# A change to a kernel

A Trainium2 kernel in Tile. Each change is traced through the code before it is run; then its result is given, and at the end why.

## The inputs

From the reference program:

~~~python
kernel_name = 'mk_recurrent_d1_jaxref_r4_6f8e87'
~~~

The reference program's inputs, by name, type and shape:

~~~text
L0_attn_x: float32 [4, 512, 512]
L0_attn_w_qkv: float32 [512, 1536]
L0_attn_w_out: float32 [512, 512]
L0_attn_q_gamma: float32 [32]
L0_attn_k_gamma: float32 [32]
L0_ffn_wq_gate: int32 [1408, 512]
L0_ffn_s_gate: float32 [1408]
L0_ffn_wq_up: int32 [1408, 512]
L0_ffn_s_up: float32 [1408]
L0_ffn_wq_down: int32 [512, 1408]
L0_ffn_s_down: float32 [512]
~~~

## The kernel

This version passes the check below.

~~~python
from contextlib import ExitStack
import numpy as np
import concourse.bass as bass
import concourse.tile as tile
from concourse import mybir
from concourse.bass import ts
from concourse.masks import make_identity
from concourse._compat import with_exitstack
F32 = mybir.dt.float32
F32R = mybir.dt.float32r
U32 = mybir.dt.uint32
I32 = mybir.dt.int32
AF = mybir.ActivationFunctionType
ALU = mybir.AluOpType
AX = mybir.AxisListType
PSUM = bass.MemoryType.PSUM
P = 128
B, N, D = 4, 512, 512
NH, HD = 16, 32
HID = 1408
NT = N // P
NC = D // P
NF = HID // P
HPG = P // HD
LN_EPS = 1e-5
RMS_EPS = 1e-6
THETA = 10000.0
ZERO_POINT = 128.0
BIG = 1e30
EXACT_MAX = 4096.0
def rope_table():
    exponent = np.arange(0, HD, 2, dtype=np.float32) / np.float32(HD)
    inv_freq = np.float32(1.0) / np.float32(THETA) ** exponent
    freqs = np.arange(N, dtype=np.float32)[:, None] * inv_freq[None, :]
    emb = np.concatenate((freqs, freqs), axis=-1)
    sign = np.where(np.arange(HD) < HD // 2, -1.0, 1.0).astype(np.float32)
    k = np.stack((np.cos(emb), np.sin(emb) * sign), axis=1)
    q = k * np.float32(-1.0 / np.sqrt(HD))
    return np.ascontiguousarray(np.stack((q, k), axis=1).astype(np.float32))
@with_exitstack
def interleaved(
    ctx: ExitStack,
    tc: tile.TileContext,
    x: bass.AP,
    w_qkv: bass.AP,
    w_out: bass.AP,
    q_gamma: bass.AP,
    k_gamma: bass.AP,
    wq_gate: bass.AP,
    s_gate: bass.AP,
    wq_up: bass.AP,
    s_up: bass.AP,
    wq_down: bass.AP,
    s_down: bass.AP,
    rope: bass.AP,
    out: bass.AP,
    wide: bass.AP,
):
    nc = tc.nc
    xf = x.rearrange("b t d -> (b t) d")
    of = out.rearrange("b t d -> (b t) d")
    const = ctx.enter_context(tc.tile_pool(name="const", bufs=1))
    seq = ctx.enter_context(tc.tile_pool(name="seq", bufs=1))
    two = ctx.enter_context(tc.tile_pool(name="two", bufs=2))
    xp = ctx.enter_context(tc.tile_pool(name="xp", bufs=NT))
    pp = ctx.enter_context(tc.tile_pool(name="pp", bufs=6))
    ptp = ctx.enter_context(tc.tile_pool(name="ptp", bufs=4))
    qp = ctx.enter_context(tc.tile_pool(name="qp", bufs=NT))
    tp_ = ctx.enter_context(tc.tile_pool(name="tmp", bufs=3))
    wk = ctx.enter_context(tc.tile_pool(name="wk", bufs=3))
    small = ctx.enter_context(tc.tile_pool(name="small", bufs=4))
    ps_a = ctx.enter_context(tc.tile_pool(name="ps_a", bufs=4, space=PSUM))
    ps_t = ctx.enter_context(tc.tile_pool(name="ps_t", bufs=2, space=PSUM))
    ps_v = ctx.enter_context(tc.tile_pool(name="ps_v", bufs=1, space=PSUM))
    ps_d = ctx.enter_context(tc.tile_pool(name="ps_d", bufs=1, space=PSUM))
    ctx.enter_context(tc.manual_schedule())
    def work(name):
        return wk.tile([P, N], F32, tag="wk", name=name)
    def bank_a(name):
        return ps_a.tile([P, 512], F32, tag="a", name=name)
    def bank_t(name):
        return ps_t.tile([P, 512], F32, tag="t", name=name)
    def heads(a):
        return a.rearrange("p (h d) -> p h d", d=HD)
    def copy(scalar, dst, src):
        if scalar:
            nc.scalar.copy(dst, src)
        else:
            nc.vector.tensor_copy(dst, src)
    x_tiles = {}
    def load_x(b, t):
        xt = xp.tile([P, D], F32, tag="x", name=f"x_{b}_{t}")
        nc.sync.dma_start(xt, xf[ts(b * NT + t, P), :])
        x_tiles[b, t] = xt
    half = HD // 2
    first = NF - 3 * (NC - 1)
    chunks = [list(range(first))] + [list(range(first + 3 * g, first + 3 * g + 3)) for g in range(NC - 1)]
    FC = 3
    ident = const.tile([P, P], F32, name="ident")
    make_identity(nc, ident)
    for t in range(NT):
        load_x(0, t)
    gam = work("gam")[:, 0 : 4 * HD].rearrange("p (a c d) -> p a c d", a=2, c=2)
    for i, g in enumerate((q_gamma, k_gamma)):
        nc.scalar.dma_start(gam[:, i, 0, :], g.partition_broadcast(P))
    tab = const.tile([P, NT, 2, 2, HD], F32, name="tab")
    nc.scalar.dma_start(tab, rope.rearrange("(t p) a c d -> p t a c d", p=P))
    wqkv = const.tile([P, NC, 3, NC, P], F32, name="wqkv")
    def load_wqkv(groups):
        for c in range(NC):
            nc.sync.dma_start(
                wqkv[:, c, :, groups, :],
                w_qkv[ts(c, P), :].rearrange("p (i g d) -> p i g d", i=3, g=NC)[:, :, groups, :],
            )
    load_wqkv(slice(0, 1))
    mask = const.tile([P, N], F32, name="mask")
    nc.gpsimd.memset(mask, 0.0)
    nc.gpsimd.affine_select(
        out=mask,
        in_=mask,
        compare_op=ALU.is_ge,
        fill=BIG,
        base=N - P,
        pattern=[[-1, N]],
        channel_multiplier=1,
    )
    wout = const.tile([P, NC, D], F32, name="wout")
    wgT = const.tile([P, NC, HID], F32R, name="wgT")
    wuT = const.tile([P, NC, HID], F32R, name="wuT")
    wdT = const.tile([P, NF, D], F32R, name="wdT")
    scales = const.tile([P, 2 * NF], F32, name="scales")
    def load_scales():
        srow = work("srow")
        at = 0
        for s in (s_gate, s_up):
            n = s.shape[0] // P
            nc.sync.dma_start(srow[at : at + n, 0:P], s.rearrange("(c p) -> c p", p=P))
            at += n
        return srow, at
    sdown = const.tile([P, D], F32, name="sdown")
    def prepare_scales(srow, at):
        tp = bank_t("sps")
        nc.tensor.transpose(tp[:, 0:at], srow[0:at, 0:P], ident[0:at, 0:at])
        nc.vector.tensor_copy(scales, tp[:, 0:at])
    def prepare_table():
        for lo, hi in ((0, half), (half, 0)):
            nc.vector.tensor_copy(gam[:, :, 1, lo : lo + half], gam[:, :, 0, hi : hi + half])
        tab_f = tab.rearrange("p t a c d -> p t (a c d)")
        gam_f = gam.rearrange("p a c d -> p (a c d)")
        nc.vector.tensor_tensor(
            tab_f, tab_f, gam_f.unsqueeze(1).to_broadcast([P, NT, 4 * HD]), ALU.mult
        )
    def preparations():
        down = 0
        for fs in chunks:
            for f in fs:
                for name, src, dst in (("g", wq_gate, wgT), ("u", wq_up, wuT)):
                    yield src[ts(f, P), :], NC, dst[:, :, ts(f, P)], f"{name}_{f}"
            while down <= fs[-1]:
                n = min(4, NF - down)
                for m in range(NC):
                    yield (
                        wq_down[ts(m, P), down * P : (down + n) * P],
                        n,
                        wdT[:, down : down + n, ts(m, P)],
                        f"d_{m}_{down}",
                    )
                down += n
    todo = list(preparations())
    n_prep = len(todo)
    largest = const.tile([P, n_prep], F32, name="largest")
    loaded, ready = [], []
    def load_weights(pool=xp, tag="x"):
        if todo:
            src, k, dst, name = todo.pop(0)
            raw = pool.tile([P, N], F32, tag=tag, name=f"w_{name}")[:, : k * P]
            nc.sync.dma_start(raw.bitcast(U32), src.bitcast(U32))
            loaded.append((raw, k, dst, name))
    def convert_weights():
        raw, k, dst, name = loaded.pop(0)
        nc.scalar.copy(raw, raw.bitcast(U32))
        ready.append((raw, k, dst, name))
    prepared = [0]
    def turn_weights():
        raw, k, dst, name = ready.pop(0)
        tp = bank_t(f"wt_{name}")
        for c in range(k):
            nc.tensor.transpose(tp[:, ts(c, P)], raw[:, ts(c, P)], ident)
        i = prepared[0]
        prepared[0] += 1
        nc.vector.tensor_scalar(
            dst,
            tp[:, : k * P].rearrange("p (c r) -> p c r", r=P),
            -ZERO_POINT,
            None,
            ALU.add,
            ALU.max,
            accum_out=largest[:, i : i + 1],
        )
    def weights(n):
        for _ in range(n):
            if ready:
                turn_weights()
        while loaded and len(ready) < 2:
            convert_weights()
        while todo and len(ready) + len(loaded) < NT:
            load_weights()
    def find_wide():
        assert prepared[0] == n_prep
        row = small.tile([P, 1], F32, tag="row", name="largest_row")
        nc.vector.tensor_reduce(row, largest, AX.X, ALU.max)
        tp = bank_t("largest_t")
        nc.tensor.transpose(tp[0:1, 0:P], row, ident)
        nc.vector.tensor_reduce(row[0:1, :], tp[0:1, 0:P], AX.X, ALU.max)
        nc.vector.tensor_single_scalar(wide, row[0:1, :], EXACT_MAX, ALU.is_gt)
    qT = seq.tile([P, N], F32, name="qT")
    kT = seq.tile([P, N], F32, name="kT")
    oT = seq.tile([P, NC, N], F32, name="oT")
    xnT = seq.tile([P, NC, N], F32, name="xnT")
    xh = seq.tile([P, NC, N], F32R, name="xh")
    xl = seq.tile([P, NC, N], F32R, name="xl")
    acc = seq.tile([P, NT, D], F32, name="acc")
    h = seq.tile([P, FC, 2, N], F32R, name="h")
    minus_half = const.tile([P, 2 * HPG], F32, name="minus_half")
    nc.gpsimd.memset(minus_half, -0.5)
    def inverse_root(dst, a, eps):
        nc.gpsimd.tensor_scalar_add(dst, a, eps)
        nc.gpsimd.tensor_tensor(dst, dst, minus_half[:, : dst.shape[-1]], ALU.pow)
    class Norm:
        def __init__(self, b):
            self.b = b
            self.mv = small.tile([P, NT, 2], F32, tag="mv", name=f"mv_{b}")
            self.rstd = small.tile([P, NT], F32, tag="ln_rstd", name=f"ln_rstd_{b}")
        def stats(self, t):
            st = small.tile([P, nc.vector.BN_STATS_DIM], F32, tag="st", name=f"st_{self.b}_{t}")
            nc.vector.bn_stats(st, x_tiles[self.b, t])
            nc.vector.bn_aggr(self.mv[:, t, :], st)
        def roots(self, ts_):
            inverse_root(self.rstd[:, ts_], self.mv[:, ts_, 1], LN_EPS)
        def apply(self, t):
            xt = x_tiles[self.b, t]
            nc.vector.tensor_scalar(
                xt, xt, self.mv[:, t, 0:1], self.rstd[:, t : t + 1], ALU.subtract, ALU.mult
            )
        def turn(self, t):
            tp = bank_t(f"xnt_{self.b}_{t}")
            for c in range(NC):
                nc.tensor.transpose(tp[:, ts(c, P)], x_tiles[self.b, t][:, ts(c, P)], ident)
            tp3 = tp.rearrange("p (c r) -> p c r", r=P)
            cols = ts(t, P)
            nc.scalar.copy(xnT[:, :, cols], tp3)
            nc.scalar.copy(xh[:, :, cols], tp3)
        def low(self, t):
            cols = ts(t, P)
            nc.gpsimd.tensor_tensor(
                xl[:, :, cols], xnT[:, :, cols], xh[:, :, cols].bitcast(F32), ALU.subtract
            )
    class Projection:
        def __init__(self, b, g):
            self.b, self.g = b, g
            self.v = two.tile([P, NT, P], F32, tag="v", name=f"v_{b}_{g}")
            self.banks, self.qk = {}, {}
        def product(self, t):
            bank = bank_a(f"qkv_{self.b}_{self.g}_{t}")[:, : 3 * P]
            for c in range(NC):
                nc.tensor.matmul(
                    bank.rearrange("p (i d) -> p i d", i=3),
                    lhsT=xnT[:, c, ts(t, P)],
                    rhs=wqkv[:, c, :, self.g, :],
                    start=(c == 0),
                    stop=(c == NC - 1),
                )
            self.banks[t] = bank
        def rotate(self, t):
            bank = self.banks[t]
            name = f"{self.b}_{self.g}_{t}"
            sq = tp_.tile([P, 2 * P], F32, tag="tmp", name=f"sq_{name}")
            nc.scalar.activation(sq, bank[:, : 2 * P], AF.Square)
            nc.scalar.copy(self.v[:, t, :], bank[:, 2 * P :])
            qk = qp.tile([P, 2 * P], F32, tag="qk", name=f"qk_{name}")
            qs = tp_.tile([P, 2 * P], F32, tag="tmp", name=f"qs_{name}")
            def four(a):
                return a.rearrange("p (i h d) -> p i h d", i=2, d=HD)
            def table(k, cols):
                a = tab[:, t, :, k, cols]
                return a.unsqueeze(2).to_broadcast([P, 2, HPG, a.shape[-1]])
            bank4 = four(bank[:, : 2 * P])
            nc.vector.tensor_tensor(four(qk), bank4, table(0, slice(0, HD)), ALU.mult)
            for lo, hi in ((0, half), (half, 0)):
                lo, hi = slice(lo, lo + half), slice(hi, hi + half)
                nc.vector.tensor_tensor(
                    four(qs)[:, :, :, lo], bank4[:, :, :, hi], table(1, lo), ALU.mult
                )
            ss = small.tile([P, 2 * HPG], F32, tag="ss", name=f"ss_{name}")
            nc.vector.tensor_reduce(ss, heads(sq), AX.X, ALU.add)
            nc.gpsimd.tensor_tensor(qk, qk, qs, ALU.add)
            inverse_root(ss, ss, HD * RMS_EPS)
            nc.gpsimd.tensor_tensor(
                heads(qk), heads(qk), ss.unsqueeze(2).to_broadcast([P, 2 * HPG, HD]), ALU.mult
            )
            self.qk[t] = qk
        def turn(self):
            for i, dst in enumerate((qT, kT)):
                tp = bank_t(f"qkt{i}_{self.b}_{self.g}")
                for t in range(NT):
                    nc.tensor.transpose(tp[:, ts(t, P)], self.qk[t][:, ts(i, P)], ident)
                copy(i == 0, dst, tp)
    class Step:
        def __init__(self, b, g, t, v, sums, pv):
            self.b, self.g, self.t, self.v, self.sums, self.pv = b, g, t, v, sums, pv
            self.keys = (t + 1) * P
            self.id = f"{b}_{g}_{t}"
            self.per = min(HPG, N // self.keys)
            self.rooms, self.probs, self.turned = [], [], []
        def scores(self):
            self.banks = []
            for j in range(HPG):
                bank = bank_a(f"sc_{self.id}_{j}")
                rows = slice(j * HD, (j + 1) * HD)
                nc.tensor.matmul(
                    bank[:, : self.keys],
                    lhsT=qT[rows, ts(self.t, P)],
                    rhs=kT[rows, : self.keys],
                    start=True,
                    stop=True,
                )
                self.banks.append(bank)
            self.least = small.tile([P, HPG], F32, tag="least", name=f"least_{self.id}")
        def probabilities(self, *js):
            for j in js:
                i = j % self.per
                if i == 0:
                    self.rooms.append(pp.tile([P, N], F32, tag="pr", name=f"pr_{self.id}_{j}"))
                pr = self.rooms[-1][:, i * self.keys : (i + 1) * self.keys]
                least = self.least[:, j : j + 1]
                nc.vector.tensor_tensor_reduce(
                    out=pr,
                    in0=self.banks[j][:, : self.keys],
                    in1=mask[:, N - self.keys :],
                    scale=float(HD),
                    scalar=3.0e38,
                    op0=ALU.add,
                    op1=ALU.min,
                    accum_out=least,
                )
                nc.scalar.activation(
                    pr,
                    pr,
                    AF.Exp,
                    bias=least,
                    scale=-1.0,
                    accum_out=self.sums[:, self.t, j : j + 1],
                )
                self.probs.append(pr)
        def turn(self, n, scalar):
            tp = bank_t(f"pt_{self.id}_{n}")
            pT = ptp.tile([P, N], F32, tag="pT", name=f"pT_{self.id}_{n}")
            for i in range(self.per):
                for k in range(self.t + 1):
                    nc.tensor.transpose(
                        tp[:, ts(i * (self.t + 1) + k, P)],
                        self.probs[n * self.per + i][:, ts(k, P)],
                        ident,
                    )
            used = self.per * self.keys
            copy(scalar, pT[:, :used], tp[:, :used])
            self.turned += [pT[:, i * self.keys : (i + 1) * self.keys] for i in range(self.per)]
        def values(self):
            for k in range(self.t + 1):
                for j in range(HPG):
                    nc.tensor.matmul(
                        self.pv[j * HD : (j + 1) * HD, ts(self.t, P)],
                        lhsT=self.v[:, k, ts(j, HD)],
                        rhs=self.turned[j][:, ts(k, P)],
                        start=(k == 0),
                        stop=(k == self.t),
                    )
        def spread_sums(self):
            nc.vector.reciprocal(self.sums, self.sums)
            self.spread = work(f"spread_{self.id}")
            nc.gpsimd.tensor_copy(
                heads(self.spread),
                self.sums.rearrange("p t j -> p (t j)")
                .unsqueeze(2)
                .to_broadcast([P, NT * HPG, HD]),
            )
        def turn_sums(self):
            tp = bank_t(f"rt_{self.id}")
            for t in range(NT):
                nc.tensor.transpose(tp[:, ts(t, P)], self.spread[:, ts(t, P)], ident)
            self.rT = work(f"rT_{self.id}")
            nc.scalar.copy(self.rT, tp)
        def divide(self):
            nc.vector.tensor_tensor(oT[:, self.g, :], self.pv, self.rT, ALU.mult)
    def steps(b, g, v):
        sums = small.tile([P, NT, HPG], F32, tag="sums", name=f"sums_{b}_{g}")
        pv = ps_v.tile([P, N], F32, tag="pv", name=f"pv_{b}_{g}")
        return [Step(b, g, t, v, sums, pv) for t in range(NT)]
    def hidden(b, f, i):
        bank = bank_a(f"h{i}_{b}_{f}")
        w = (wgT, wuT)[i]
        for c in range(NC):
            for a in (xh, xl):
                nc.tensor.matmul(
                    bank,
                    lhsT=w[:, c, ts(f, P)],
                    rhs=a[:, c, :],
                    start=(c == 0 and a is xh),
                    stop=(c == NC - 1 and a is xl),
                )
        return bank
    def gate(b, f, bank):
        sil = work(f"sil_{b}_{f}")
        nc.scalar.activation(sil, bank, AF.Silu, scale=scales[:, f : f + 1])
        return sil
    def gated(sil, f, bank, to):
        up = scales[:, NF + f : NF + f + 1]
        nc.vector.scalar_tensor_tensor(sil, bank, up, sil, ALU.mult, ALU.mult)
        nc.scalar.copy(to[:, 0, :], sil)
        nc.gpsimd.tensor_tensor(to[:, 1, :], sil, to[:, 0, :].bitcast(F32), ALU.subtract)
    def contract(b, g, t):
        bank = ps_d.tile([P, D], F32, tag="dn", name=f"dn_{b}_{g}_{t}")
        fs = chunks[g]
        for i, f in enumerate(fs):
            for a in range(2):
                nc.tensor.matmul(
                    bank,
                    lhsT=h[:, i, a, ts(t, P)],
                    rhs=wdT[:, f, :],
                    start=(i == 0 and a == 0),
                    stop=(f == fs[-1] and a == 1),
                )
        def add():
            at = acc[:, t, :]
            if g == 0:
                nc.vector.tensor_copy(at, bank)
            else:
                nc.vector.tensor_tensor(at, bank, at, ALU.add)
            if g == NC - 1:
                nc.gpsimd.tensor_tensor(at, at, sdown, ALU.mult)
        return add
    class Result:
        def __init__(self, b):
            self.b, self.gates, self.x = b, [], {}
        def gate(self):
            for t in range(NT):
                o = xp.tile([P, D], F32, tag="x", name=f"o_{self.b}_{t}")
                nc.scalar.activation(o, acc[:, t, :], AF.Silu)
                self.gates.append(o)
        def load(self, t):
            self.x[t] = work(f"xr_{self.b}_{t}")
            nc.sync.dma_start(self.x[t], xf[ts(self.b * NT + t, P), :])
        def project(self, t):
            self.bank = bank_a(f"so_{self.b}_{t}")
            for g in range(NC):
                nc.tensor.matmul(
                    self.bank,
                    lhsT=oT[:, g, ts(t, P)],
                    rhs=wout[:, g, :],
                    start=(g == 0),
                    stop=(g == NC - 1),
                )
        def store(self, t):
            o = self.gates[t]
            nc.vector.tensor_tensor(o, self.bank, o, ALU.mult)
            nc.gpsimd.tensor_tensor(o, o, self.x[t], ALU.add)
            nc.sync.dma_start(of[ts(self.b * NT + t, P), :], o)
    def hidden_window(b, g, last, fresh, result):
        if result is not None:
            result.gate()
        def drain(i):
            if last is not None:
                last.turn(i, scalar=False)
                last.turn(i + 1, scalar=True)
        fills = [
            lambda: drain(0),
            lambda: drain(2),
            lambda: (last.spread_sums() if last is not None else None, fresh.turn()),
        ]
        for i, f in enumerate(chunks[g]):
            bank = hidden(b, f, 0)
            sil = gate(b, f, bank)
            if fills:
                fills.pop(0)()
            bank = hidden(b, f, 1)
            gated(sil, f, bank, h[:, i])
            if fills:
                fills.pop(0)()
            if b == 0:
                weights(2)
        if last is not None:
            last.turn_sums()
            last.values()
    def attention_window(b, g, last, s, fresh, norm, stats, result):
        def turned(t):
            if norm is not None:
                norm.turn(t)
                norm.low(t)
        def project(t):
            if fresh is not None:
                fresh.product(t)
        def rotate(t):
            if fresh is not None:
                fresh.rotate(t)
            if stats is not None:
                if t < 2:
                    stats.stats(2 * t)
                    stats.stats(2 * t + 1)
                else:
                    if t == 2:
                        stats.roots(slice(0, NT))
                    stats.apply(2 * t - 4)
                    stats.apply(2 * t - 3)
        def beside(t):
            if b == 0:
                weights(2)
            if result is not None:
                result.project(t)
                result.store(t)
        s[0].scores()
        s[0].probabilities(0, 1, 2, 3)
        add = contract(b, g, 0)
        turned(0)
        s[1].scores()
        add()
        s[1].probabilities(0, 1, 2, 3)
        if last is not None:
            last.divide()
        add = contract(b, g, 1)
        s[0].turn(0, scalar=False)
        project(0)
        add()
        s[0].values()
        rotate(0)
        turned(1)
        beside(0)
        add = contract(b, g, 2)
        s[2].scores()
        add()
        s[2].probabilities(0, 1, 2, 3)
        s[1].turn(0, scalar=True)
        s[1].turn(1, scalar=False)
        project(1)
        s[1].values()
        rotate(1)
        turned(2)
        beside(1)
        add = contract(b, g, 3)
        s[3].scores()
        add()
        s[3].probabilities(0, 1)
        s[2].turn(0, scalar=True)
        s[3].probabilities(2)
        s[2].turn(1, scalar=False)
        s[3].probabilities(3)
        project(2)
        s[2].turn(2, scalar=True)
        s[2].turn(3, scalar=False)
        rotate(2)
        turned(3)
        beside(2)
        project(3)
        s[2].values()
        rotate(3)
        beside(3)
    units = [(b, g) for b in range(B) for g in range(NC)]
    def prologue():
        norm, fresh = Norm(0), Projection(0, 0)
        for _ in range(6):
            load_weights(pp, "pr")
        scales_in = load_scales()
        load_wqkv(slice(1, NC))
        nc.sync.dma_start(sdown, s_down.partition_broadcast(P))
        for t in range(NT):
            norm.stats(t)
            norm.roots(slice(t, t + 1))
            if t:
                norm.apply(t - 1)
                norm.turn(t - 1)
        norm.apply(NT - 1)
        norm.turn(NT - 1)
        prepare_table()
        for t in range(NT):
            norm.low(t)
        fresh.product(0)
        fresh.rotate(0)
        convert_weights()
        convert_weights()
        for t in range(1, NT):
            fresh.product(t)
            weights(2)
            fresh.rotate(t)
        prepare_scales(*scales_in)
        return fresh
    fresh, last, norm = prologue(), None, None
    for u, (b, g) in enumerate(units):
        result = Result(b - 1) if g == 0 and b else None
        hidden_window(b, g, last, fresh, result)
        if result is not None:
            for t in range(NT):
                result.load(t)
        if (b, g) == (0, 1):
            nc.sync.dma_start(wout, w_out.rearrange("(c p) m -> p c m", p=P))
        stats = None
        if g == NC - 2 and b + 1 < B:
            if b == 0:
                find_wide()
            for t in range(NT):
                load_x(b + 1, t)
            stats = norm = Norm(b + 1)
        s = steps(b, g, fresh.v)
        fresh = Projection(*units[u + 1]) if u + 1 < len(units) else None
        attention_window(
            b, g, last, s, fresh, norm if g == NC - 1 and b + 1 < B else None, stats, result
        )
        last = s[3]
    result = Result(B - 1)
    result.gate()
    for n in range(HPG):
        last.turn(n, scalar=n % 2)
    last.spread_sums()
    last.turn_sums()
    last.values()
    last.divide()
    for t in range(NT):
        result.load(t)
    for t in range(NT):
        result.project(t)
        result.store(t)
@with_exitstack
def in_float32(
    ctx: ExitStack,
    tc: tile.TileContext,
    x: bass.AP,
    w_qkv: bass.AP,
    w_out: bass.AP,
    q_gamma: bass.AP,
    k_gamma: bass.AP,
    wq_gate: bass.AP,
    s_gate: bass.AP,
    wq_up: bass.AP,
    s_up: bass.AP,
    wq_down: bass.AP,
    s_down: bass.AP,
    rope: bass.AP,
    out: bass.AP,
):
    nc = tc.nc
    xf = x.rearrange("b t d -> (b t) d")
    of = out.rearrange("b t d -> (b t) d")
    const = ctx.enter_context(tc.tile_pool(name="const", bufs=1))
    xp = ctx.enter_context(tc.tile_pool(name="xp", bufs=2 * NT))
    xtp = ctx.enter_context(tc.tile_pool(name="xtp", bufs=1))
    seq = ctx.enter_context(tc.tile_pool(name="seq", bufs=4))
    pp = ctx.enter_context(tc.tile_pool(name="pp", bufs=6))
    ptp = ctx.enter_context(tc.tile_pool(name="ptp", bufs=6))
    wk = ctx.enter_context(tc.tile_pool(name="wk", bufs=8))
    small = ctx.enter_context(tc.tile_pool(name="small", bufs=4))
    ps_acc = ctx.enter_context(tc.tile_pool(name="ps_acc", bufs=4, space=PSUM))
    ps_mm = ctx.enter_context(tc.tile_pool(name="ps_mm", bufs=3, space=PSUM))
    ps_pv = ctx.enter_context(tc.tile_pool(name="ps_pv", bufs=1, space=PSUM))
    def work(name, dtype=F32):
        return wk.tile([P, N], dtype, tag="wk", name=name)
    def mm_bank(name):
        return ps_mm.tile([P, 512], F32, tag="mm", name=name)
    def acc_bank(name):
        return ps_acc.tile([P, 512], F32, tag="acc", name=name)
    copies = [0]
    def evacuate(dst, src):
        copies[0] += 1
        if copies[0] % 2:
            nc.vector.tensor_copy(dst, src)
        else:
            nc.scalar.copy(dst, src)
    def load_x(b):
        tiles = []
        for t in range(NT):
            xt = xp.tile([P, D], F32, tag="x", name=f"x_{b}_{t}")
            nc.sync.dma_start(xt, xf[ts(b * NT + t, P), :])
            tiles.append(xt)
        return tiles
    ident = const.tile([P, P], F32, name="ident")
    make_identity(nc, ident)
    x_next = load_x(0)
    wqkv = const.tile([P, NC, 3 * D], F32, name="wqkv")
    for c in range(NC):
        nc.sync.dma_start(wqkv[:, c, :], w_qkv[ts(c, P), :])
    mask = const.tile([P, N], F32, name="mask")
    nc.gpsimd.memset(mask, 0.0)
    nc.gpsimd.affine_select(
        out=mask,
        in_=mask,
        compare_op=ALU.is_ge,
        fill=BIG,
        base=N - P,
        pattern=[[-1, N]],
        channel_multiplier=1,
    )
    gam = const.tile([P, 2, 2, HD], F32, name="gam")
    half = HD // 2
    for i, g in enumerate((q_gamma, k_gamma)):
        nc.sync.dma_start(gam[:, i, 0, :], g.partition_broadcast(P))
        nc.sync.dma_start(gam[:, i, 1, 0:half], g[half:HD].partition_broadcast(P))
        nc.sync.dma_start(gam[:, i, 1, half:HD], g[0:half].partition_broadcast(P))
    tab = const.tile([P, NT, 2, 2, HD], F32, name="tab")
    nc.sync.dma_start(tab, rope.rearrange("(t p) a c d -> p t a c d", p=P))
    tab_f = tab.rearrange("p t a c d -> p t (a c d)")
    gam_f = gam.rearrange("p a c d -> p (a c d)")
    nc.vector.tensor_tensor(
        tab_f, tab_f, gam_f.unsqueeze(1).to_broadcast([P, NT, 4 * HD]), ALU.mult
    )
    wout = const.tile([P, NC, D], F32, name="wout")
    nc.sync.dma_start(wout, w_out.rearrange("(c p) m -> p c m", p=P))
    scales = const.tile([P, 2 * NF + NC], F32, name="scales")
    srow = work("srow")
    at = 0
    for s in (s_gate, s_up, s_down):
        n = s.shape[0] // P
        nc.sync.dma_start(srow[at : at + n, 0:P], s.rearrange("(c p) -> c p", p=P))
        at += n
    sps = mm_bank("sps")
    nc.tensor.transpose(sps[:, 0:at], srow[0:at, 0:P], ident[0:at, 0:at])
    nc.vector.tensor_copy(scales, sps[:, 0:at])
    wgT = const.tile([P, NC, HID], F32, name="wgT")
    wuT = const.tile([P, NC, HID], F32, name="wuT")
    wdT = const.tile([P, NF, D], F32, name="wdT")
    def prepare(src, scale, n, dst, name):
        raw = work(f"raw_{name}", I32)
        nc.sync.dma_start(raw[:, : n * P], src)
        wf = work(f"wf_{name}")
        nc.vector.tensor_scalar(
            wf[:, : n * P], raw[:, : n * P], -ZERO_POINT, scale, ALU.add, ALU.mult
        )
        tp = mm_bank(f"wt_{name}")
        for c in range(n):
            nc.tensor.transpose(tp[:, ts(c, P)], wf[:, ts(c, P)], ident)
        tp3 = tp[:, : n * P].rearrange("p (c r) -> p c r", r=P)
        evacuate(dst, tp3)
    def preparations():
        for i, (src, dst) in enumerate(((wq_gate, wgT), (wq_up, wuT))):
            for f in range(NF):
                col = i * NF + f
                yield (src[ts(f, P), :], scales[:, col : col + 1], NC, dst[:, :, ts(f, P)], f"{i}_{f}")
        for m in range(NC):
            for f in range(0, NF, 4):
                n = min(4, NF - f)
                col = 2 * NF + m
                yield (
                    wq_down[ts(m, P), f * P : (f + n) * P],
                    scales[:, col : col + 1],
                    n,
                    wdT[:, f : f + n, ts(m, P)],
                    f"2_{m}_{f}",
                )
    todo = list(preparations())
    def normalise(b, x_tiles):
        xnT = xtp.tile([P, NC, N], F32, tag="xnT", name=f"xnT_{b}")
        mv = small.tile([P, NT, 2], F32, tag="mv", name=f"mv_{b}")
        for t in range(NT):
            st = small.tile([P, nc.vector.BN_STATS_DIM], F32, tag="st", name=f"st_{b}_{t}")
            nc.vector.bn_stats(st, x_tiles[t])
            nc.vector.bn_aggr(mv[:, t, :], st)
        rstd = small.tile([P, NT], F32, tag="ln_rstd", name=f"ln_rstd_{b}")
        nc.vector.tensor_scalar_add(rstd, mv[:, :, 1], LN_EPS)
        nc.scalar.sqrt(rstd, rstd)
        nc.vector.reciprocal(rstd, rstd)
        for t in range(NT):
            xn = work(f"xn_{b}_{t}")
            nc.vector.tensor_scalar(
                xn, x_tiles[t], mv[:, t, 0:1], rstd[:, t : t + 1], ALU.subtract, ALU.mult
            )
            tp = mm_bank(f"xnt_{b}_{t}")
            for c in range(NC):
                nc.tensor.transpose(tp[:, ts(c, P)], xn[:, ts(c, P)], ident)
            tp3 = tp.rearrange("p (c r) -> p c r", r=P)
            evacuate(xnT[:, :, ts(t, P)], tp3)
        return xnT
    def project_qkv(b, xnT):
        qT = seq.tile([P, NC, N], F32, tag="seq", name=f"qT_{b}")
        kT = seq.tile([P, NC, N], F32, tag="seq", name=f"kT_{b}")
        v = seq.tile([P, NT, D], F32, tag="seq", name=f"v_{b}")
        def rotated(t):
            banks = []
            for i in range(3):
                bank = acc_bank(f"qk_{b}_{t}_{i}") if i < 2 else mm_bank(f"v_{b}_{t}")
                for c in range(NC):
                    nc.tensor.matmul(
                        bank,
                        lhsT=xnT[:, c, ts(t, P)],
                        rhs=wqkv[:, c, ts(i, D)],
                        start=(c == 0),
                        stop=(c == NC - 1),
                    )
                banks.append(bank)
            nc.scalar.copy(v[:, t, :], banks[2])
            ss = small.tile([P, 2, NH], F32, tag="ss", name=f"ss_{b}_{t}")
            for i in range(2):
                sq = work(f"sq_{b}_{t}_{i}")
                nc.scalar.activation(sq, banks[i], AF.Square)
                nc.vector.tensor_reduce(
                    ss[:, i, :], sq.rearrange("p (h d) -> p h d", d=HD), AX.X, ALU.add
                )
            nc.vector.tensor_scalar(ss, ss, 1.0 / HD, RMS_EPS, ALU.mult, ALU.add)
            nc.scalar.sqrt(ss, ss)
            nc.vector.reciprocal(ss, ss)
            res = []
            for i in range(2):
                qn = work(f"qn_{b}_{t}_{i}")
                qn3 = qn.rearrange("p (h d) -> p h d", d=HD)
                nc.vector.tensor_tensor(
                    qn3,
                    banks[i].rearrange("p (h d) -> p h d", d=HD),
                    ss[:, i, :].unsqueeze(2).to_broadcast([P, NH, HD]),
                    ALU.mult,
                )
                qc = work(f"qc_{b}_{t}_{i}")
                qc3 = qc.rearrange("p (h d) -> p h d", d=HD)
                cos = tab[:, t, i, 0, :].unsqueeze(1).to_broadcast([P, NH, HD])
                nc.gpsimd.tensor_tensor(qc3, qn3, cos, ALU.mult)
                qs = work(f"qs_{b}_{t}_{i}")
                qs3 = qs.rearrange("p (h d) -> p h d", d=HD)
                for lo, hi in ((0, half), (half, 0)):
                    sin = tab[:, t, i, 1, lo : lo + half].unsqueeze(1)
                    nc.vector.tensor_tensor(
                        qs3[:, :, lo : lo + half],
                        qn3[:, :, hi : hi + half],
                        sin.to_broadcast([P, NH, half]),
                        ALU.mult,
                    )
                nc.gpsimd.tensor_tensor(qc, qc, qs, ALU.add)
                res.append(qc)
            return res
        def turn(t, pair):
            for i, dst in enumerate((qT, kT)):
                tp = mm_bank(f"qkt_{b}_{t}_{i}")
                for g in range(NC):
                    nc.tensor.transpose(tp[:, ts(g, P)], pair[i][:, ts(g, P)], ident)
                evacuate(dst[:, :, ts(t, P)], tp.rearrange("p (g r) -> p g r", r=P))
        before = None
        for t in range(NT):
            pair = rotated(t)
            if before is not None:
                turn(*before)
            before = (t, pair)
        turn(*before)
        return qT, kT, v
    def attention(b, qT, kT, v, between):
        oT = seq.tile([P, NC, N], F32, tag="seq", name=f"oT_{b}")
        sums, pvs = {}, {}
        def scores(g, t):
            if t == 0:
                sums[g] = small.tile([P, NT, HPG], F32, tag="sums", name=f"sums_{b}_{g}")
            keys = (t + 1) * P
            banks = []
            for j in range(HPG):
                bank = acc_bank(f"sc_{b}_{g}_{t}_{j}")
                rows = slice(j * HD, (j + 1) * HD)
                nc.tensor.matmul(
                    bank[:, :keys],
                    lhsT=qT[rows, g, ts(t, P)],
                    rhs=kT[rows, g, :keys],
                    start=True,
                    stop=True,
                )
                banks.append(bank)
            least = small.tile([P, HPG], F32, tag="least", name=f"least_{b}_{g}_{t}")
            probs = []
            for j in range(HPG):
                pr = pp.tile([P, N], F32, tag="pr", name=f"pr_{b}_{g}_{t}_{j}")
                nc.vector.tensor_tensor_reduce(
                    out=pr[:, :keys],
                    in0=banks[j][:, :keys],
                    in1=mask[:, N - keys :],
                    scale=1.0,
                    scalar=3.0e38,
                    op0=ALU.add,
                    op1=ALU.min,
                    accum_out=least[:, j : j + 1],
                )
                nc.scalar.activation(
                    pr[:, :keys],
                    pr[:, :keys],
                    AF.Exp,
                    bias=least[:, j : j + 1],
                    scale=-1.0,
                    accum_out=sums[g][:, t, j : j + 1],
                )
                probs.append(pr)
            return probs
        def values(g, t, probs):
            if t == 0:
                pvs[g] = ps_pv.tile([P, N], F32, tag="pv", name=f"pv_{b}_{g}")
            keys = (t + 1) * P
            turned = []
            for j in range(HPG):
                tp = mm_bank(f"pt_{b}_{g}_{t}_{j}")
                for k in range(t + 1):
                    nc.tensor.transpose(tp[:, ts(k, P)], probs[j][:, ts(k, P)], ident)
                pT = ptp.tile([P, N], F32, tag="pT", name=f"pT_{b}_{g}_{t}_{j}")
                evacuate(pT[:, :keys], tp[:, :keys])
                turned.append(pT)
            for k in range(t + 1):
                for j in range(HPG):
                    head = g * HPG + j
                    nc.tensor.matmul(
                        pvs[g][j * HD : (j + 1) * HD, ts(t, P)],
                        lhsT=v[:, k, ts(head, HD)],
                        rhs=turned[j][:, ts(k, P)],
                        start=(k == 0),
                        stop=(k == t),
                    )
            if t == NT - 1:
                finish(g)
        def finish(g):
            nc.vector.reciprocal(sums[g], sums[g])
            spread = work(f"spread_{b}_{g}")
            nc.gpsimd.tensor_copy(
                spread.rearrange("p (s d) -> p s d", d=HD),
                sums[g].rearrange("p t j -> p (t j)").unsqueeze(2).to_broadcast([P, NT * HPG, HD]),
            )
            tp = mm_bank(f"rt_{b}_{g}")
            for t in range(NT):
                nc.tensor.transpose(tp[:, ts(t, P)], spread[:, ts(t, P)], ident)
            rT = work(f"rT_{b}_{g}")
            nc.scalar.copy(rT, tp)
            nc.vector.tensor_tensor(oT[:, g, :], pvs[g], rT, ALU.mult)
        before = None
        for g in range(NC):
            for t in range(NT):
                probs = scores(g, t)
                between()
                if before is not None:
                    values(*before)
                before = (g, t, probs)
        values(*before)
        return oT
    def project_out(b, oT):
        s = seq.tile([P, NT, D], F32, tag="seq", name=f"s_{b}")
        for t in range(NT):
            bank = mm_bank(f"so_{b}_{t}")
            for g in range(NC):
                nc.tensor.matmul(
                    bank,
                    lhsT=oT[:, g, ts(t, P)],
                    rhs=wout[:, g, :],
                    start=(g == 0),
                    stop=(g == NC - 1),
                )
            evacuate(s[:, t, :], bank)
        return s
    def ffn(b, xnT, s, x_tiles):
        down = [acc_bank(f"dn_{b}_{t}") for t in range(NT)]
        def hidden(f):
            banks = []
            for i, w in enumerate((wgT, wuT)):
                bank = mm_bank(f"h_{b}_{f}_{i}")
                for c in range(NC):
                    nc.tensor.matmul(
                        bank,
                        lhsT=w[:, c, ts(f, P)],
                        rhs=xnT[:, c, :],
                        start=(c == 0),
                        stop=(c == NC - 1),
                    )
                banks.append(bank)
            h = work(f"h_{b}_{f}")
            nc.scalar.activation(h, banks[0], AF.Silu)
            nc.vector.tensor_tensor(h, h, banks[1], ALU.mult)
            return h
        def contract(f, h):
            for t in range(NT):
                nc.tensor.matmul(
                    down[t],
                    lhsT=h[:, ts(t, P)],
                    rhs=wdT[:, f, :],
                    start=(f == 0),
                    stop=(f == NF - 1),
                )
        before = None
        for f in range(NF):
            h = hidden(f)
            if before is not None:
                contract(*before)
            before = (f, h)
        contract(*before)
        for t in range(NT):
            o = work(f"o_{b}_{t}")
            nc.scalar.activation(o, down[t], AF.Silu)
            nc.vector.tensor_tensor(o, o, s[:, t, :], ALU.mult)
            nc.gpsimd.tensor_tensor(o, o, x_tiles[t], ALU.add)
            nc.sync.dma_start(of[ts(b * NT + t, P), :], o)
    for b in range(B):
        x_tiles = x_next
        xnT = normalise(b, x_tiles)
        qT, kT, v = project_qkv(b, xnT)
        if b + 1 < B:
            x_next = load_x(b + 1)
        def between():
            for _ in range(3):
                if todo:
                    prepare(*todo.pop(0))
        oT = attention(b, qT, kT, v, between)
        s = project_out(b, oT)
        ffn(b, xnT, s, x_tiles)
def attn_times_ffn(tc: tile.TileContext, *args: bass.AP):
    nc = tc.nc
    with tc.tile_pool(name="flag", bufs=1) as flag:
        wide = flag.tile([1, 1], I32, name="wide")
        interleaved(tc, *args, wide=wide)
        over = nc.values_load(wide, min_val=0, max_val=1)
        with tc.If(over != 0):
            in_float32(tc, *args)
_INS = [
    "L0_attn_x",
    "L0_attn_w_qkv",
    "L0_attn_w_out",
    "L0_attn_q_gamma",
    "L0_attn_k_gamma",
    "L0_ffn_wq_gate",
    "L0_ffn_s_gate",
    "L0_ffn_wq_up",
    "L0_ffn_s_up",
    "L0_ffn_wq_down",
    "L0_ffn_s_down",
]
def kernel(**inputs):
    import concourse.bacc as bacc
    from concourse.bass_utils import run_bass_kernel_spmd
    nc = bacc.Bacc("TRN2", target_bir_lowering=False, num_devices=1)
    given = {name: np.ascontiguousarray(inputs[name]) for name in _INS}
    given["rope"] = rope_table()
    arrays, args = {}, []
    for name, a in given.items():
        arrays[f"in_{name}"] = a
        args.append(
            nc.dram_tensor(f"in_{name}", a.shape, mybir.dt.from_np(a.dtype), kind="ExternalInput").ap()
        )
    args.append(nc.dram_tensor("out_0", (B, N, D), F32, kind="ExternalOutput").ap())
    with tile.TileContext(nc) as tc:
        attn_times_ffn(tc, *args)
    r = run_bass_kernel_spmd(nc, [arrays], core_ids=[0])
    return r.results[0]["out_0"]
~~~

## The check

Each version is built for the chip and then run in the instruction-level simulator with its race detector on. The run must end, and the outputs must be finite and agree with the reference within bounds. A version can fail by a data race, a semaphore race, a deadlock, NaN or inf, wrong values, a read of memory that it has not written, or a refusal by the build. The simulator fills memory that was never written with NaN and refuses most reads of bytes that still belong to an earlier tile. Tile gives a tile its slot at its first write; tiles of one tag take their slots in the order in which the code first writes them, while other ready work may be reordered; a deadlock over slots is found when the kernel is built.

## Change 1, to the kernel above

~~~diff
--- before.py
+++ after.py
@@ -441,7 +441,7 @@
         return add
     class Result:
         def __init__(self, b):
-            self.b, self.gates, self.x = b, [], {}
+            self.b, self.gates, self.banks, self.x = b, [], {}, {}
         def gate(self):
             for t in range(NT):
                 o = xp.tile([P, D], F32, tag="x", name=f"o_{self.b}_{t}")
@@ -450,22 +450,26 @@
         def load(self, t):
             self.x[t] = work(f"xr_{self.b}_{t}")
             nc.sync.dma_start(self.x[t], xf[ts(self.b * NT + t, P), :])
-        def project(self, t):
-            self.bank = bank_a(f"so_{self.b}_{t}")
-            for g in range(NC):
+        def project(self, t, groups=range(NC)):
+            if groups[0] == 0:
+                self.banks[t] = bank_a(f"so_{self.b}_{t}")
+            for g in groups:
                 nc.tensor.matmul(
-                    self.bank,
+                    self.banks[t],
                     lhsT=oT[:, g, ts(t, P)],
                     rhs=wout[:, g, :],
                     start=(g == 0),
                     stop=(g == NC - 1),
                 )
-        def store(self, t):
+        def store(self, t, cut=False):
             o = self.gates[t]
-            nc.vector.tensor_tensor(o, self.bank, o, ALU.mult)
-            nc.gpsimd.tensor_tensor(o, o, self.x[t], ALU.add)
+            for i, cols in enumerate((slice(0, D // 2), slice(D // 2, D)) if cut else (slice(0, D),)):
+                a = o[:, cols]
+                nc.vector.tensor_tensor(a, self.banks[t][:, cols], a, ALU.mult)
+                engine = nc.vector if i else nc.gpsimd
+                engine.tensor_tensor(a, a, self.x[t][:, cols], ALU.add)
             nc.sync.dma_start(of[ts(self.b * NT + t, P), :], o)
-    def hidden_window(b, g, last, fresh, result):
+    def hidden_window(b, g, last, fresh, result, beside):
         if result is not None:
             result.gate()
         def drain(i):
@@ -486,31 +490,22 @@
             gated(sil, f, bank, h[:, i])
             if fills:
                 fills.pop(0)()
+            for e in beside[i]:
+                e()
             if b == 0:
                 weights(2)
         if last is not None:
             last.turn_sums()
             last.values()
-    def attention_window(b, g, last, s, fresh, norm, stats, result):
+    def attention_window(b, g, last, s, fresh, norm, result):
         def turned(t):
             if norm is not None:
                 norm.turn(t)
                 norm.low(t)
         def project(t):
-            if fresh is not None:
-                fresh.product(t)
+            fresh.product(t)
         def rotate(t):
-            if fresh is not None:
-                fresh.rotate(t)
-            if stats is not None:
-                if t < 2:
-                    stats.stats(2 * t)
-                    stats.stats(2 * t + 1)
-                else:
-                    if t == 2:
-                        stats.roots(slice(0, NT))
-                    stats.apply(2 * t - 4)
-                    stats.apply(2 * t - 3)
+            fresh.rotate(t)
         def beside(t):
             if b == 0:
                 weights(2)
@@ -563,6 +558,54 @@
         s[2].values()
         rotate(3)
         beside(3)
+    def last_window(b, g, last, s, result):
+        s[0].scores()
+        s[0].probabilities(0, 1, 2, 3)
+        add = contract(b, g, 0)
+        s[1].scores()
+        add()
+        s[1].probabilities(0, 1, 2, 3)
+        last.divide()
+        add = contract(b, g, 1)
+        s[0].turn(0, scalar=False)
+        s[2].scores()
+        s[2].probabilities(0)
+        add()
+        s[2].probabilities(1, 2, 3)
+        s[0].values()
+        add = contract(b, g, 2)
+        s[1].turn(0, scalar=False)
+        s[1].turn(1, scalar=False)
+        s[3].scores()
+        s[3].probabilities(0)
+        add()
+        s[3].probabilities(1)
+        s[1].values()
+        add = contract(b, g, 3)
+        s[2].turn(0, scalar=False)
+        s[3].probabilities(2)
+        s[2].turn(1, scalar=False)
+        s[3].probabilities(3)
+        s[2].turn(2, scalar=False)
+        s[2].turn(3, scalar=False)
+        add()
+        s[3].spread_sums()
+        result.project(0, range(NC - 1))
+        s[2].values()
+        s[3].turn(0, scalar=False)
+        result.project(1, range(NC - 1))
+        s[3].turn(1, scalar=False)
+        result.project(2, range(NC - 1))
+        s[3].turn(2, scalar=False)
+        s[3].turn(3, scalar=True)
+        s[3].turn_sums()
+        result.project(3, range(NC - 1))
+        s[3].values()
+        s[3].divide()
+        result.gate()
+        for t in range(NT):
+            result.project(t, range(NC - 1, NC))
+            result.store(t, cut=t == NT - 1)
     units = [(b, g) for b in range(B) for g in range(NC)]
     def prologue():
         norm, fresh = Norm(0), Projection(0, 0)
@@ -595,38 +638,37 @@
     fresh, last, norm = prologue(), None, None
     for u, (b, g) in enumerate(units):
         result = Result(b - 1) if g == 0 and b else None
-        hidden_window(b, g, last, fresh, result)
+        beside = [[], [], []]
+        if g == NC - 2 and b + 1 < B:
+            for t in range(NT):
+                load_x(b + 1, t)
+            norm = Norm(b + 1)
+            beside[1] += [lambda t=t: norm.stats(t) for t in (0, 1)]
+            beside[2] += [lambda t=t: norm.stats(t) for t in (2, 3)]
+            beside[2].append(lambda: norm.roots(slice(0, NT)))
+        if g == NC - 1 and b + 1 < B:
+            for i, tiles in enumerate(((0,), (1, 2), (3,))):
+                beside[i] += [lambda t=t: norm.apply(t) for t in tiles]
+        hidden_window(b, g, last, fresh, result, beside)
         if result is not None:
             for t in range(NT):
                 result.load(t)
         if (b, g) == (0, 1):
             nc.sync.dma_start(wout, w_out.rearrange("(c p) m -> p c m", p=P))
-        stats = None
-        if g == NC - 2 and b + 1 < B:
-            if b == 0:
-                find_wide()
-            for t in range(NT):
-                load_x(b + 1, t)
-            stats = norm = Norm(b + 1)
+        if (b, g) == (0, NC - 2):
+            find_wide()
         s = steps(b, g, fresh.v)
-        fresh = Projection(*units[u + 1]) if u + 1 < len(units) else None
+        if u + 1 == len(units):
+            break
+        fresh = Projection(*units[u + 1])
         attention_window(
-            b, g, last, s, fresh, norm if g == NC - 1 and b + 1 < B else None, stats, result
+            b, g, last, s, fresh, norm if g == NC - 1 and b + 1 < B else None, result
         )
         last = s[3]
     result = Result(B - 1)
-    result.gate()
-    for n in range(HPG):
-        last.turn(n, scalar=n % 2)
-    last.spread_sums()
-    last.turn_sums()
-    last.values()
-    last.divide()
     for t in range(NT):
         result.load(t)
-    for t in range(NT):
-        result.project(t)
-        result.store(t)
+    last_window(b, g, last, s, result)
 @with_exitstack
 def in_float32(
     ctx: ExitStack,
~~~

### Trace

1. The diff, hunk by hunk.
   - `Result.__init__`: adds the dict `banks`.
   - `project`: takes `groups`, and allocates a bank of tag "a" only when `groups[0] == 0`. `store`: can cut columns in halves, with the second add on Vector.
   - `hidden_window`: takes `beside`, a list of three lists, run before `weights(2)`.
   - `attention_window`: drops `stats` and the None guards on `fresh`.
   - `last_window`: new. Among the tags it touches are "a", "t", "pr", "pT", "dn", "pv", "x", "wk", and "least" and "sums" of pool `small`.
   - Unit loop: `load_x`, `Norm`, stats, roots and apply move into hidden windows; `find_wide` keeps its place after the window; `break` at the last unit.
   - Tail: the old drain goes. Four `result.load(t)` (tag "wk") now come before `last_window`.

2. `project` and `store`. `range(4)[0]` is 0 and `range(3)[0]` is 0, so both allocate; `range(3, 4)[0]` is 3, so the second part reuses `self.banks[t]`. Start is set at g=0 and stop at g=3. Four split groups stay open at once, one per "a" bank. The Trainium skill's PSUM page says that a first matmul clears bits in its own 2 KiB bank only, so open groups in separate banks keep their sums. The Vector multiply reads one PSUM input and one SBUF input. The GpSimd and Vector adds read SBUF only. Legal.

3. Does moving `load_x(1, t)` ahead of `hidden_window(0, 2)` starve the "x" tag (4 slots)?
   - Preparations: 22 gate/up + 4 + 4 + 4 down = 34.
   - Turned: prologue 6, hidden(0,0) 4 → 10, attention(0,0) 8 → 18, hidden(0,1) 6 → 24, attention(0,1) 8 → 32.
   - On entry to (0,2), `todo` and `loaded` are empty and `ready` holds 2 raw tiles. Thus x_1_0 and x_1_1 find slots, while x_1_2 and x_1_3 wait for the transposes of the first `weights(2)`, at i=0.
   - Those transposes need only `ident`, converted raw data and a "t" bank. No sync DMA stands between. Stats of tiles 2 and 3 run at i=2. No cycle here.
   - `prepared` reaches 34 in that window, before `find_wide`.

4. Normalisation order. For g=2, `beside[1]` runs stats 0 and 1; `beside[2]` runs stats 2 and 3, then roots over all four columns, after each `mv` column is written. For g=3, apply runs as 0; 1, 2; 3, and `norm.turn` is in the following attention window. `chunks[2]` and `chunks[3]` have three entries each, so every list is reached; `chunks[0]` has two, with empty lists beside it. The lambdas read `norm` while it still names `Norm(b+1)`. For b≥1 the "x" slots come from output tiles stored in window (b,0). In-place apply precedes every transpose of its tile.

5. The break. At (3,3), `s = steps(...)` runs first, then `break`. `last` is still step 3 of unit (3,2), which `hidden_window(3,3)` has drained with `turn_sums` and `values`. `last_window` calls `last.divide()` before `s[0].values()` first writes the sole "pv" bank. Names resolve correctly.

6. Tags "pr" (6 slots) and "pT" (4) in `last_window`. Rooms: s[0] 1, s[1] 2, s[2] 4, s[3] 4. `s[0].turn` precedes the s[2] rooms, giving 2+4=6. Both s[1] turns precede s[3] rooms 0 and 1, giving 4+2=6. Then `s[2].turn(0)` precedes room 2 and `s[2].turn(1)` precedes room 3. For "pT", `s[1].values()` precedes the four s[2] turns, and `s[2].values()` precedes s[3]'s. Each "dn" bank is added before the next `contract`. The counts fit.

7. Tag "a" (4 banks). All s[3] score banks are read by `probabilities(3)` before `result.project(0, ...)`. Then so_3_0 to so_3_3 occupy all four, and nothing later asks for a fifth. This closes.

8. Tag "wk": `wk = ... bufs=3`, and `work()` always uses tag "wk". First writes near the end, in code order:
   - sil tiles and spread_3_2_3, then rT_3_2_3 in `turn_sums` of `hidden_window(3,3)`;
   - xr_3_0, xr_3_1, xr_3_2, xr_3_3 from `for t in range(NT): result.load(t)`;
   - spread_3_3_3 from `s[3].spread_sums()`;
   - rT_3_3_3 from `s[3].turn_sums()`.

   rT_3_2_3 is freed by `last.divide()`. Then xr_3_0, 1 and 2 hold all three slots. Who frees one? The only reader of xr_3_0 is the add `a, a, self.x[t][:, cols]` in `result.store(0)`.

9. Can `store(0)` run without a new "wk" slot? Its multiply reads `self.banks[0]`, completed by `project(0, range(3, 4))`, which reads `oT[:, 3, ...]`. Those bytes are written for sequence 3 by `s[3].divide()`, which reads `self.rT` = rT_3_3_3, made from spread_3_3_3. Both need a "wk" slot, and both come after xr_3_3 in the tag's order. So xr_3_3 waits for store(0), store(0) for divide, divide for rT, and rT for spread, which is queued behind xr_3_3. Even if spread could overtake xr_3_3, three xr tiles still fill the tag. Stores 1 and 2 depend on the same divide, so they free nothing sooner.

10. Does the same four-load pattern close in windows (b, 0), b≥1? There xr_3 also waits for store(0). But `last.spread_sums()` and `last.turn_sums()` were already issued in `hidden_window`, and `attention_window` takes no "wk" tile before store(0) in `beside(0)`. `last.divide()` uses the existing rT. That case progresses. The old tail likewise placed spread, rT and divide before the loads; the new tail reverses this.

11. Weighing. The early x loads, split accumulation and other tags hold. The "wk" cycle is independent of timing: three slots, four held or pending xr tiles, and two tiles needed before any can be released. It should be found while slots are assigned at build, before any value is computed. Forecast: deadlock.

Verdict before the run: it deadlocks (chance of passing: 3 in 100).

### Result

The version deadlocked.

~~~text
DeadlockException: Deadlock detected!
Tile xr_3_3_6831 (needed by I-6832, InstDMACopy from kernel.py::452) is waiting for a slot of tag 'wk' of pool 'wk' (bufs=3); all of that tag's slots are held by xr_3_0_6825, xr_3_1_6827, xr_3_2_6829.
If the tiles on a line above must be live at the same time, raise bufs= for their tag or give some of them another tag.
  line 1081, in kernel: with tile.TileContext(nc) as tc:
~~~

## Trying a fix

Step 9 found it. xr_3_3 waits at kernel.py::452 in tag 'wk' (bufs=3) behind xr_3_0, xr_3_1 and xr_3_2, whose adds need the spread and rT queued after it. One slot must stay open until `s[3].divide()`, so only two loads may come first.

~~~diff
--- before.py
+++ after.py
@@ -603,4 +603,6 @@
         s[3].values()
         s[3].divide()
+        for t in range(2, NT):
+            result.load(t)
         result.gate()
         for t in range(NT):
@@ -667,5 +669,5 @@
         last = s[3]
     result = Result(B - 1)
-    for t in range(NT):
+    for t in range(2):
         result.load(t)
     last_window(b, g, last, s, result)
~~~

Two xr tiles leave one slot, which passes from rT_3_2_3 to spread, then rT, then xr_3_2 after the last divide. xr_3_3 waits only for the first store's add, whose operands are then available. No load stands on the sync queue before a transfer that the divide needs. Counts for "pr", "pT", "a" and "x" recount as fitting; a hidden fault in the new ordering remains the smaller risk. Chance of passing: 90 in 100.

The patched version passed the check.

The run confirms that two early loads leave the tail room to finish, for the check; the patched version was not run on a chip. The patch cures the fault. It gives up the early issue of the loads of tiles 2 and 3, while the split groups stay. All four loads could instead follow `s[3].divide()`, at the cost of the other two early loads; no run tested that, nor either hunk alone.

## Why change 1 failed

A tag closes on itself when its `bufs` slots are all held by tiles whose last reader depends on a later first write of the same tag. The rule follows from the stated slot order and from `work()`, which gives every tile one tag. Before the change the old tail issued `spread_sums`, `turn_sums` and `divide` ahead of the loads, so the fourth load waited only for `store(0)`, which could then run.

On a chip. The build stops while the instructions are being ordered, so no program exists and nothing reaches a chip.

The trace in hindsight. The trace's forecast was right, and steps 8 and 9 decided it; both hold. The build found the cycle, as step 11 expected. Step 10's contrast with the (b, 0) windows agrees with the pass, since those windows still issue four loads in a row. The patched version keeps the early x loads and the split groups, and its pass bears out steps 3, 4 and 7.

To carry over. When loads are hoisted ahead of a tail, list every later tile of the same tag that must be written before the first loaded tile can be released, and check that `bufs` leaves room for them beside the loaded tiles, counting one slot for tiles that follow each other: here spread and rT shared a single slot, because spread is released before rT is first written. Here the single reader of xr_3_0 stood behind two further `work()` tiles.
